# A change to a kernel

A Trainium2 kernel in raw Bass. Each change is traced through the code before it is run; then its result is given, and at the end why.

## The inputs

From the reference program:

~~~python
kernel_name = 'mk_sandwich_d1_jaxref_r4_d6cbc8'
~~~

The reference program's inputs, by name, type and shape:

~~~text
L0_attn_x: float32 [4, 1024, 256]
L0_attn_W_in: float32 [512, 256]
L0_attn_conv_w: float32 [256, 3]
L0_attn_W_x: float32 [96, 256]
L0_attn_W_dt: float32 [256, 64]
L0_attn_b_dt: float32 [256]
L0_attn_A_log: float32 [256, 16]
L0_attn_D_param: float32 [256]
L0_attn_W_C: float32 [256, 16]
L0_attn_W_out: float32 [256, 256]
L0_ffn_gate_w: float32 [8, 256]
L0_ffn_W1: float32 [8, 256, 1024]
L0_ffn_b1: float32 [8, 1024]
L0_ffn_W2: float32 [8, 1024, 256]
L0_ffn_b2: float32 [8, 256]
L0_ffn_sW1: float32 [256, 1024]
L0_ffn_sb1: float32 [1024]
L0_ffn_sW2: float32 [1024, 256]
L0_ffn_sb2: float32 [256]
~~~

## The kernel

This version passes the check below. Parts that the changes do not touch are left out, as marked.

~~~python
import itertools
from contextlib import ExitStack
import concourse.bass as bass
from concourse import mybir
T, D, F, E, NB, TB = 4096, 256, 1024, 8, 4, 1024
NC, TC = 8, 512
NTOK = T // 128
ROUND_END = [3, 5, 8]
NR = len(ROUND_END)
ROUND = [range(4 * a, 4 * b) for a, b in zip([0] + ROUND_END, ROUND_END)]
WIDE = max(map(len, ROUND))
TILES = [-(-(2 * TC * n - E * 255) // 256) for n in ROUND_END]
# ... lines 13 to 22 left out
NA, NS = 9, 8
# ... lines 24 to 26 left out
NGEN, NALL = 5, 8
# ... lines 28 to 35 left out
ROUTED = routed_order()
def round_of(group):
    kind, m = group
    return NR - 1 if kind == "d" else next(r for r in range(NR) if m < TILES[r])
def units(group):
    kind, m = group
    return [m] if kind == "t" else [NT + 2 * m, NT + 2 * m + 1]
def columns(group):
    kind, m = group
# ... lines 45 to 50 left out
def timetable():
    rows, groups, agenda = [], [], []
    use, posted, open_uses = itertools.count(), set(), set()
    now, room_for, listed = [0], [NGEN], [0]
    def say(*row):
        rows.append(row)
        if row[0] in TAKING:
            open_uses.add(row[-1])
        elif row[0] in GIVING:
            open_uses.discard(used(row[0], row[1:]))
# ... lines 61 to 72 left out
    def normalised(kind, i, split):
        say("stats", kind, i)
        yield
        yield
        say("normal", kind, i, split)
        yield
        yield
    def crossed(step, i):
# ... lines 81 to 84 left out
        say(step + "_out", i, 0, g0)
        yield
# ... lines 87 to 114 stand in the diff
        yield
        say("dbc_out", i, d)
        yield
        say("dt", i, 0, t0)
# ... lines 119 to 130 left out
        yield
        yield
# ... lines 133 to 141 stand in the diff
        while decayed[0] < min(m, 32 * NC):
            say("decay", *divmod(decayed[0], 32))
# ... lines 144 to 264 left out
    def take(group):
        groups.append(group)
        return len(groups) - 1
# ... lines 268 to 381 left out
    use = itertools.count()
# ... lines 383 to 458 left out
GIVING = {"xT_out", "nT_out", "xc_out", "z_out", "dbc_out", "dt_sum", "yadd", "gated", "lg_out",
          "place", "turn_out", "up_out", "down_out"}
TOP, WEIGH, PLACE = 14, 3, 7
CARRIES = 10
# ... lines 463 to 476 stand in the diff
        return "yadd", 2 * i + n + 1
    if step == "wout":
        return "gated", 2 * i + n + 1
# ... lines 480 to 489 left out
def banks():
    where, turns, before, held, last, at, size = {}, {}, {}, set(), {}, -1, NGEN
# ... lines 492 to 494 left out
        elif step in TAKING and a[-1] not in where:
# ... lines 496 to 506 left out
        elif step in GIVING:
            held.discard(where[used(step, a)])
    return where, turns, before
PLAN, GROUPS = timetable()
EMPTIED = {row[-1]: e for row in PLAN if (e := emptied(row[0], row[1:]))}
BANK, TURN, BEFORE = banks()
# ... lines 513 to 517 left out
SLOT = {(row[1], row[2]): row[3] for row in PLAN if row[0] == "fetch"}
# ... lines 519 to 529 left out
    return value, [slot[True, k] for k in range(NY)]
# ... lines 531 to 537 stand in the diff
    x1_d = nc.dram_tensor("x1_d", [T, D], f32, kind="Internal").ap()
    xn_d = nc.dram_tensor("xn_d", [T, D], f32, kind="Internal").ap()
    acc_d = nc.dram_tensor("acc_d", [T + 128, D], f32, kind="Internal").ap()
    list_d = nc.dram_tensor("list_d", [LROWS * 128, 3], f32, kind="Internal").ap()
    lists = list_d.rearrange("(r p) w -> p r w", p=128)
    with ExitStack() as ctx:
        at = [nc.sbuf_base + -nc.sbuf_base % 32]
        def put(name, shape, dt=f32):
            n = 2 if dt == bf16 else 4
            for s in shape[1:]:
                n *= s
            a = nc.alloc_sbuf_tensor_at(name, shape, dt, offset=at[0]).ap()
            at[0] += n + -n % 32
            return a
        def sem(name):
            return ctx.enter_context(nc.semaphore(name))
        def rows8(a):
            return a.rearrange("(j p) d -> p j d", p=128)
        C = put("C", [128, CW])
        SEL = put("SEL", [96, 16], bf16)
        ident, tri, ones = C[:, CI:CI + 128], C[:, CT:CT + 128], C[:, CO:CO + 8]
        iom8, iota = C[:, CM8:CM8 + 8], C[:, CIOTA:CIOTA + MOST]
        filled, begun = C[:, CBASE:CBASE + 8], C[:, CFIRST:CFIRST + 8]
        mhalf, eps = C[:, CMH:CMH + 4], C[:, CEP:CEP + 1]
        VAL = put("VAL", [128, 64, 3])
        wxz = put("wxz", [128, 2, 512])
        wx = put("wx", [128, 2, 128])
        wdt = put("wdt", [128, 256])
        wout = put("wout", [128, 2, 256])
        wg = put("wg", [128, 2, 8])
        cw = put("cw", [128, 2, 3])
        bdt = put("bdt", [128, 2])
        nea = put("nea", [128, 2, 16])
# ... lines 571 to 586 left out
        fi = put("fi", [128, 8], i32)
# ... lines 588 to 597 stand in the diff
        hT = [put(f"hT{i}", [128, 8, 256]) for i in range(2)]
# ... lines 599 to 608 left out
        xnb = put("xnb", [128, 4, 256])
        bp32 = xnb[0:64, 0:2, :].rearrange("p j d -> p (j d)")
        xnT = put("xnT", [128, 2, 512])
        xs = [put(f"xs{i}", [128, 2, 512]) for i in range(2)]
        dts = [put(f"dts{i}", [128, 2, 512]) for i in range(2)]
        us = [put(f"us{i}", [128, 2, 512]) for i in range(2)]
        zs = [put(f"zs{i}", [128, 4, 256]) for i in range(2)]
# ... lines 616 to 622 stand in the diff
        nb = put("nb", [128, 4, 256])
        yb = nb.rearrange("p (c j) d -> p c (j d)", c=2)
# ... lines 625 to 630 stand in the diff
        more = at[0]
        bb1 += [put(f"bb1{i}", [128, 8]) for i in (2, 3)]
        bb2 += [put(f"bb2{i}", [128, D]) for i in (2, 3)]
        X1 = [put(f"X1{n}", [128, 2, 256]) for n in range(16)]
        assert at[0] <= SBUF_END
        at[0] = weights
        ACC = [put(f"ACC{n}", [128, 2, 256]) for n in range(16)]
        assert at[0] <= kept
        PSUM = ctx.enter_context(nc.psum_tensor("psum", [128, 8 * 512], f32))
        PS = [PSUM[:, 512 * i:512 * i + 512] for i in range(8)]
# ... lines 641 to 646 stand in the diff
            sem(n) for n in ("edge_mv", "edge_normal", "edge_turned", "edge_copied", "edge_xc", "edge_done"))
        statd = {k: sem(f"stats{k}_done") for k in (1, 2, 3, 4)}
        rstd = {k: sem(f"rstd{k}_done") for k in (1, 2, 3, 4)}
        nmd = {k: sem(f"nm{k}_done") for k in (1, 2, 3, 4)}
        norma = {k: sem(f"normal{k}_by_act") for k in (1, 2, 3, 4)}
        normv = {k: sem(f"normal{k}_by_dve") for k in (1, 2, 3, 4)}
        xT_out, z_out = sem("xT_out"), sem("z_out")
# ... lines 654 to 660 stand in the diff
        ymul, yadd, gated = sem("ymul"), sem("yadd"), sem("gated")
        x1p, x1v = sem("x1_by_pool"), sem("x1_by_dve")
        got_xr = [sem(f"got_xr{i}") for i in range(2)]
        st_x1, st_xn = sem("stored_x1"), sem("stored_xn")
        nT_out, lg_out = sem("nT_out"), sem("lg_out")
        up_out, gelu, down_out = sem("up_out"), sem("gelu"), sem("down_out")
# ... lines 667 to 670 left out
        got_g = [sem(f"got_g{i}") for i in range(2)]
        got_w = {w: [sem(f"got_{w}{i}") for i in range(4)] for w in ("w1", "w2")}
        turn_out = sem("turn_out")
        st_y, st_sh = ([sem(f"stored_{k}{i}") for i in range(NY)] for k in "ys")
        got_l = [sem(f"got_l{i}") for i in range(NC)]
        got_acc = [sem(f"got_acc{i}") for i in range(NC)]
# ... lines 677 to 683 stand in the diff
        def xrows(i):
            return x[i // 2][TC * (i % 2):TC * (i % 2) + TC, :]
        def act_normals(kind, i):
            return 4 * (i + 1) - (2 if i >= (0 if kind == 1 else NC - 1) else 0)
# ... lines 688 to 690 left out
        def wait_ids(eng, group):
            n = SET_OF[group]
# ... lines 693 to 698 stand in the diff
            def take(g):
                if BEFORE[g] is not None:
                    name, value = BEFORE[g]
                    eng.wait_ge(emptying[name], value)
                return bank(g)
            for step, *a in PLAN:
# ... lines 705 to 738 stand in the diff
                    for j in range(2):
                        for k in range(2):
                            t = eng.matmul(ps[:, 256 * j:256 * j + 256],
                                           xnT[:, k, 128 * (2 * q + j):128 * (2 * q + j) + 128],
                                           wxz[:, k, 256:512], start=k == 0, stop=k == 1)
                    t.then_inc(full[BANK[g]], 1)
                elif step == "dbc":
                    i, g = a
# ... lines 747 to 753 stand in the diff
                elif step == "dt":
                    i, c, g = a
                    ps = take(g)
# ... lines 757 to 763 stand in the diff
                    i, n = a
# ... lines 765 to 773 left out
                elif step == "cmat":
                    i, c, g = a
                    ps = take(g)
                    eng.matmul(ps, wc[:, 128 * c:128 * c + 128], dbc[i % 2][96:112, :],
                               start=True, stop=True).then_inc(full[BANK[g]], 1)
                elif step == "wout":
                    i, q, g = a
# ... lines 781 to 786 stand in the diff
                                           yb[:, k, 128 * (2 * q + j):128 * (2 * q + j) + 128],
                                           wout[:, k, :], start=k == 0, stop=k == 1)
                    t.then_inc(full[BANK[g]], 1)
# ... lines 790 to 887 left out
        def _(eng):
# ... lines 889 to 896 left out
            def apply(kind, i):
                eng.wait_ge(nmd[kind], i + 1)
                for j in (1, 3):
                    eng.tensor_scalar(into(kind, i, j), of(kind, i, j), rs[kind][i % 2][:, j:j + 1],
                                      nm[kind][i % 2][:, j:j + 1], ALU.mult, ALU.add).then_inc(normv[kind], 1)
            read = None
# ... lines 903 to 909 left out
            def over_j(v, n=8):
                return v.unsqueeze(1).to_broadcast([128, n, 8])
            def best(score, m, oh, w):
                one(top, eng.reduce_max(m[:, 0:w], score, axis=AX.X))
                one(top, eng.tensor_tensor(eq[:, 0:w, :], score, over_e(m[:, 0:w], w), ALU.is_equal))
# ... lines 915 to 933 stand in the diff
                        elif kind == 2 and j == 0:
                            eng.wait_ge(gated, 2 * b + 2)
# ... lines 936 to 948 left out
                    i.then_inc(statd[kind], 1)
                    eng.wait_ge(statd[kind], 2 * b + 1)
                    if b >= 2:
                        eng.wait_ge(nmd[kind], b - 1)
                    for j in range(n):
# ... lines 954 to 961 stand in the diff
                                                 ALU.mult, ALU.mult).then_inc(edge_mv, 1)
# ... lines 963 to 973 stand in the diff
                    eng.scalar_tensor_tensor(dts[i % 2][:, c, :], bank(g), 1e-5, dts[i % 2][:, c, :],
                                             ALU.add, ALU.add).then_inc(dt_done, 1)
                elif step == "mult":
# ... lines 977 to 986 left out
                elif step == "scan":
# ... lines 988 to 991 left out
                    if n:
                        s = 30 * i + k - 2
                        to = S[:, s % NS, :]
                        if s >= NS:
# ... lines 996 to 998 left out
                                eng.wait_ge(carried, CARRIES * (j // 2) + 3 + last // 4)
# ... lines 1000 to 1005 stand in the diff
                    else:
                        first = 0.0
                    eng.tensor_tensor_scan(to, A[m % NA], BB[(m // 2) % 2] if c else UB, first,
                                           ALU.mult, ALU.add).then_inc(scan, 1)
# ... lines 1010 to 1148 left out
                elif step == "result":
                    i, = a
                    for q in range(2):
# ... lines 1152 to 1158 left out
                        eng.tensor_tensor(X1[n], X1[n], ACC[n], ALU.add).then_inc(resd, 1)
        @block.scalar
        def _(eng):
            def exp_ln():
                eng.preload_act_table_set("natural_log_exp_and_others")
            def evacuate(g):
# ... lines 1165 to 1176 stand in the diff
                    for j in act_tiles(both):
                        if kind == 4:
# ... lines 1179 to 1195 stand in the diff
                    if i >= 2 and c == 0:
# ... lines 1197 to 1203 stand in the diff
                    ps = evacuate(g)
                    if i >= 2 and q == 0:
                        eng.wait_ge(gated, 2 * (i - 1))
                    eng.copy(zs[i % 2][:, 2 * q:2 * q + 2, :], ps.rearrange("p (j d) -> p j d", j=2)).then_inc(z_out, 1)
                elif step == "silu":
                    i, = a
                    if i == 0:
                        eng.wait_ge(edge_x, 1)
                        eng.copy(edge, PS[1][:, 0:16].rearrange("p (c t) -> p c t", c=2)).then_inc(edge_done, 1)
                        eng.wait_ge(edge_done, 1)
                    for c in range(2):
                        e, t, k = (i - 1, 0, 0) if i % 2 else (i + 1, 511, 2)
                        eng.wait_ge(conv, 4 * i + 2 * c + 2)
                        eng.activation(xs[i % 2][:, c, t:t + 1], edge[:, c, e:e + 1], ACT.Identity,
# ... lines 1218 to 1232 stand in the diff
                elif step == "mid_out":
                    i, = a
                    eng.wait_ge(mid, i + 1)
                    eng.copy(bst[i % 2][0:64, :], bp32).then_inc(mid_out, 1)
                elif step == "low_out":
                    i, = a
                    eng.wait_ge(low, i + 1)
                    eng.copy(bst[i % 2][0:32, :], bp32[0:32, :]).then_inc(low_out, 1)
                elif step == "dt_out":
                    i, c, g = a
# ... lines 1243 to 1255 stand in the diff
                        eng.activation(bank(gs[c]), bank(gs[c]), ACT.Ln, bias=1.0).then_inc(softp, 1)
# ... lines 1257 to 1266 stand in the diff
                elif step == "nT_out":
                    i, c, g = a
                    ps = evacuate(g)
# ... lines 1270 to 1282 left out
                elif step == "up_out":
# ... lines 1284 to 1289 left out
                    if kind == "d":
# ... lines 1291 to 1293 left out
                        for f in range(4):
                            t = eng.activation(hT[n % 2][:, f0 + f, 128 * k:128 * k + 128], ps[:, 128 * f:128 * f + 128],
                                               fn, bias=bb1[SLOT["w1", unit]][:, f0 + f:f0 + f + 1])
                    else:
                        bias = sb1t
                        if kind == "t":
                            wait_weights(eng, "w1", what[0])
                            bias = bb1[SLOT["w1", what[0]]]
                        elif n == 0 and u == 0:
                            eng.wait_ge(got_s, 64)
                        for f in range(2):
                            t = eng.activation(hT[n % 2][:, 2 * u + f, :], ps[:, 256 * f:256 * f + 256], fn,
                                               bias=bias[:, 2 * u + f:2 * u + f + 1])
                    t.then_inc(up_out, 1)
                elif step == "gelu":
                    n, last = a
                    eng.wait_ge(up_out, 4 * n + 4)
                    eng.activation(hT[n % 2], hT[n % 2], ACT.Gelu).then_inc(gelu, 1)
                    if last:
# ... lines 1313 to 1326 stand in the diff
                        eng.wait_ge(norma[kind], act_normals(kind, b - 2))
                    eng.tensor_scalar(r, mv[kind][b % 2][:, :, 1], 1e-5, None, ALU.add).then_inc(rstd[kind], 1)
                    eng.tensor_scalar(m, mv[kind][b % 2][:, :, 0], -1.0, None, ALU.mult).then_inc(rstd[kind], 1)
                    eng.wait_ge(rstd[kind], 3 * b + 1)
# ... lines 1331 to 1364 stand in the diff
                    s = 30 * i + k - 2
                    eng.wait_ge(scan, 32 * i + k + 1)
                    if i % 2 == 0 and n == 0:
                        eng.tensor_copy(carry[:, k:k + 1], S0[i % 2][c][:, 511:512]).then_inc(carried, 1)
                    elif i % 2 == 0 and (k % 4 == 1 or k == 31):
                        first = k - (k - 2) % 4
                        at = (s - (k - first)) % NS
                        eng.tensor_copy(carry[:, first:k + 1].unsqueeze(2),
                                        S[:, at:at + k + 1 - first, 511:512]).then_inc(carried, 1)
                    if n:
                        to, of = S0[i % 2][c], S[:, s % NS, :]
# ... lines 1376 to 1413 left out
                elif step == "scatter":
                    n, = a
                    eng.wait_ge(down_out, n + 1)
                    at, r = ROUTED.index(GROUPS[n]), round_of(GROUPS[n])
# ... lines 1418 to 1432 left out
        def _(eng):
            def load_x(i):
                if i:
                    eng.wait_ge(low_out, i)
# ... lines 1437 to 1459 stand in the diff
            eng.dma_start(sb2t, sb2.unsqueeze(0).to_broadcast([128, D])).then_inc(got_s, 16)
            eng.dma_start(VAL, vals.rearrange("p (n w) -> p n w", w=3)).then_inc(got_val, 16)
# ... lines 1462 to 1551 left out
def kernel(**inputs):
# ... lines 1553 to 1557 left out
    def a(name):
        return np.ascontiguousarray(inputs[name])
    def t(name):
        return np.ascontiguousarray(np.asarray(inputs[name]).T)
# ... lines 1562 to 1575 left out
    pads = np.zeros((LROWS * 128, 3), np.int32)
    pads[:, 1] = T + np.arange(LROWS * 128) % 128
    sel = np.zeros((96, 16), ml_dtypes.bfloat16)
# ... lines 1579 to 1588 stand in the diff
        "b1": np.ascontiguousarray(np.asarray(inputs[Fp + "b1"]).reshape(E, 8, 128).transpose(0, 2, 1)),
# ... lines 1590 to 1598 left out
    build(nc, out=out, **aps)
    r = run(nc, [arrays], core_ids=[0])
    return r.results[0]["out"]
~~~

## The check

Each version is built for the chip and then run in the instruction-level simulator with its race detector on. The run must end, and the outputs must be finite and agree with the reference within bounds. A version can fail by a data race, a semaphore race, a deadlock, NaN or inf, wrong values, a read of memory that it has not written, or a refusal by the build. The simulator fills memory that was never written with NaN and refuses most reads of bytes that still belong to an earlier tile.

## Change 1, to the kernel above

~~~diff
--- before.py
+++ after.py
@@ -87,28 +87,48 @@
         say(step + "_out", i, 1, g1)
         yield
     def prep(i):
-        yield from normalised(1, i, i == 0)
+        if i:
+            say("normal", 1, i, False)
+            yield
+            yield
+        else:
+            yield from normalised(1, 0, True)
         yield from crossed("xT", i)
         x0, x1, z0, z1 = (next(use) for _ in range(4))
         say("xc", i, 0, x0)
         yield
-        say("xc", i, 1, x1)
-        say("xc_out", i, 0, x0)
-        yield
-        say("z", i, 0, z0)
-        say("conv", i, 0)
-        say("xc_out", i, 1, x1)
-        yield
-        say("z", i, 1, z1)
-        say("conv", i, 1)
-        say("z_out", i, 0, z0)
-        yield
-        say("z_out", i, 1, z1)
-        yield
-        say("silu", i)
-        yield
-        yield
-        yield
+        if i:
+            say("xc", i, 1, x1)
+            say("xc_out", i, 0, x0)
+            yield
+            say("z", i, 0, z0)
+            say("conv", i, 0, x0)
+            say("xc_out", i, 1, x1)
+            yield
+            say("z", i, 1, z1)
+            say("conv", i, 1, x1)
+            say("z_out", i, 0, z0)
+            yield
+            say("z_out", i, 1, z1)
+            yield
+            say("silu", i)
+            yield
+            yield
+            yield
+        else:
+            say("stats_x", 1)
+            say("stats_x", 2)
+            say("xc", i, 1, x1)
+            say("z", i, 0, z0)
+            say("z", i, 1, z1)
+            for c, x in enumerate((x0, x1)):
+                say("xc_out", i, c, x)
+                say("conv", i, c, x)
+            say("silu", i)
+            say("z_out", i, 0, z0)
+            say("z_out", i, 1, z1)
+            for n in (3, 4):
+                say("stats_x", n)
         d, t0, t1 = (next(use) for _ in range(3))
         say("dbc", i, d)
         yield
@@ -133,9 +153,13 @@
         yield
         if i + 1 < NC:
             say("load_x", i + 1)
-        say("dt_sum", i, 0, t0)
-        say("dt_sum", i, 1, t1)
-        say("u", i)
+        if not i:
+            for n in (5, 6, 7):
+                say("stats_x", n)
+            say("scale_x")
+        for c, t in enumerate((t0, t1)):
+            say("dt_sum", i, c, t)
+            say("u", i, c)
         yield
     decayed = [0]
     def decay_until(m):
@@ -463,14 +487,16 @@
 SELECTED = [19 * (r + 1) for r in range(NR)] + [19 * NR + 16]
 def used(step, a):
     return a[2] if step == "up_out" else a[-1]
+def taps(i, c):
+    return 6 * i + 3 * c - 1 if i else c + 1
 def emptied(step, a):
     i, n = (*a, 0, 0)[:2]
     if step in ("xT", "nT", "z"):
         return step + "_out", 2 * i + n + 1
     if step == "xc":
-        return "xc_out", 6 * i + 3 * n + 3
+        return ("xc_out", taps(i, n)) if i else ("conv", 2 * n + 2)
     if step == "dbc":
-        return "bp_out", i + 1
+        return ("bp_out", i + 1) if i else ("mid", 1)
     if step == "dt":
         return "dt_done", 2 * i + n + 1
     if step == "cmat":
@@ -531,7 +557,7 @@
 STORED, ALL_STORED = stored()
 def act_tiles(split):
     return (0, 2) if split else range(4)
-def build(nc, x, W_inT, conv_w, W_xT, W_dtT, b_dt, A_log, D_param, W_CT, W_outT, gate_wT,
+def build(nc, x, x_edge, W_inT, conv_w, W_xT, W_dtT, b_dt, A_log, D_param, W_CT, W_outT, gate_wT,
           W1, b1, W2, b2, sW1, sb1, sW2, sb2, cst, sel, vals, pads, out):
     f32, bf16, i32, u32 = mybir.dt.float32, mybir.dt.bfloat16, mybir.dt.int32, mybir.dt.uint32
     ALU, ACT, AX = mybir.AluOpType, mybir.ActivationFunctionType, mybir.AxisListType
@@ -588,10 +614,12 @@
         ff_, av, te, ts, vv, dv, xx = (put(f"e{i}", [128, 8]) for i in range(7))
         ef, ad = put("ef", [128, MOST]), put("ad", [128, MOST])
         stats = put("stats", [128, 4, 6])
-        mv = {k: [put(f"mv{k}{i}", [128, 4, 2]) for i in range(2)] for k in (1, 2, 3, 4)}
-        scale = put("scale", [128, 4, 2, 2, 4])
-        rs = {k: [scale[:, k - 1, i, 0, :] for i in range(2)] for k in (1, 2, 3, 4)}
-        nm = {k: [scale[:, k - 1, i, 1, :] for i in range(2)] for k in (1, 2, 3, 4)}
+        mv = {k: [put(f"mv{k}{i}", [128, 4, 2]) for i in range(2)] for k in (2, 3, 4)}
+        scale = put("scale", [128, 3, 2, 2, 4])
+        rs = {k: [scale[:, k - 2, i, 0, :] for i in range(2)] for k in (2, 3, 4)}
+        nm = {k: [scale[:, k - 2, i, 1, :] for i in range(2)] for k in (2, 3, 4)}
+        first_mv, first_scale = put("mv1", [128, NC, 4, 2]), put("scale1", [128, 2, NC, 4])
+        mv[1], rs[1], nm[1] = ([t[:, i] for i in range(NC)] for t in (first_mv, first_scale[:, 0], first_scale[:, 1]))
         edge = put("edge", [128, 2, 8])
         carry = put("carry", [128, 32])
         nT = [put(f"nT{i}", [128, 2, 512]) for i in range(3)]
@@ -616,7 +644,9 @@
         dbc = [put(f"dbc{i}", [128, 512]) for i in range(2)]
         bst = [put(f"bst{i}", [96, 512], bf16) for i in range(2)]
         wc = nc.alloc_sbuf_tensor_at("wc", [128, 256], f32, offset=at[0] - 1024).ap()[96:112, :]
+        decays = at[0]
         A = [put(f"A{i}", [128, 512]) for i in range(NA)]
+        states = at[0]
         S0 = [[put(f"Ssum{i}{c}", [128, 512]) for c in range(2)] for i in range(2)]
         S = put("S", [128, NS, 512])
         gb = put("gb", [128, 4, 256])
@@ -625,6 +655,11 @@
         assert at[0] <= SBUF_END
         at[0] = weights
         hx, hxT = put("hx", [128, 256]), put("hxT", [128, 2, 8])
+        at[0] = decays
+        xa = [put(f"xa{i}", [128, 4, 256]) for i in range(1, 5)]
+        assert at[0] <= states
+        at[0] = states
+        xa = [None] + xa + [put(f"xa{i}", [128, 4, 256]) for i in range(5, NC)]
         at[0] = kept
         w1 += [put(f"w1{i}", [128, 2, F]) for i in (2, 3)]
         w2 += [put(f"w2{i}", [128, 8, D]) for i in (2, 3)]
@@ -641,6 +676,7 @@
         BB, UB = PS[0:2], PS[2]
         full = [sem(f"full{i}") for i in range(NALL)]
         got_x = [sem(f"got_x{i}") for i in range(2)]
+        got_xa, got_cw, got_wo = [sem(f"got_xa{i}") for i in range(NC)], sem("got_cw"), sem("got_wo")
         got_hx, got_c, got_wx, got_v, got_s = sem("got_hx"), sem("got_c"), sem("got_wx"), sem("got_v"), sem("got_s")
         nea_exp, nea_neg = sem("nea_exp"), sem("nea_neg")
         edge_mv, edge_n, edge_t, edge_tc, edge_x, edge_done = (
@@ -654,7 +690,7 @@
         xc_out, conv, edged, xs_done, zs_done = (sem(n) for n in ("xc_out", "conv", "edged", "xs_done", "zs_done"))
         dbc_out, bp_out, mid, mid_out, low, low_out = (
             sem(n) for n in ("dbc_out", "bp_out", "less_high", "mid_out", "less_mid", "low_out"))
-        dt_out, softp, dt_done = sem("dt_out"), sem("softplus"), sem("dt_done")
+        dt_out, relu, softp, dt_done = sem("dt_out"), sem("relu"), sem("softplus"), sem("dt_done")
         u_done = sem("u_done")
         spread, decay, mult, scan, nsum = sem("spread"), sem("decay"), sem("mult"), sem("scan"), sem("nsum")
         carried = sem("carried")
@@ -677,7 +713,7 @@
         resd = sem("result")
         st_out = [sem(f"stored_out{i}") for i in range(4)]
         emptying = {"xT_out": xT_out, "nT_out": nT_out, "xc_out": xc_out, "z_out": z_out,
-                    "bp_out": bp_out, "dt_done": dt_done, "yadd": yadd, "gated": gated, "lg_out": lg_out,
+                    "bp_out": bp_out, "conv": conv, "mid": mid, "dt_done": dt_done, "yadd": yadd, "gated": gated, "lg_out": lg_out,
                     "place": place, "turn_out": turn_out, "up_out": up_out, "down_out": down_out, "scan": scan}
         def bank(g):
             return PS[(3 + BANK[g]) % 8]
@@ -693,6 +729,20 @@
             eng.wait_ge(got_id[n], 16 * sum(len(units(g)) for g in SETS[n]))
         def wait_weights(eng, w, unit):
             eng.wait_ge(got_w[w][SLOT[w, unit]], 32 * FILLED[w, unit])
+        def less_high(eng, i):
+            eng.wait_ge(dbc_out, i + 1)
+            eng.wait_ge(bp_out, i + 1)
+            eng.wait_ge(xT_out, 2 * i + 2)
+            eng.tensor_tensor(bp32, dbc[i % 2][0:64, :], bst[i % 2][0:64, :], ALU.subtract).then_inc(mid, 1)
+        def less_mid(eng, i):
+            eng.wait_ge(mid_out, i + 1)
+            eng.tensor_tensor(bp32[0:32, :], bp32[0:32, :], bst[i % 2][0:32, :], ALU.subtract).then_inc(low, 1)
+        def times_x(eng, i, c):
+            eng.wait_ge(dt_done, 2 * i + c + 1)
+            eng.wait_ge(xs_done, 2 * i + c + 1)
+            if i >= 2:
+                eng.wait_ge(mult, 32 * (i - 1))
+            eng.tensor_tensor(us[i % 2][:, c, :], dts[i % 2][:, c, :], xs[i % 2][:, c, :], ALU.mult).then_inc(u_done, 1)
         block = ctx.enter_context(nc.Block())
         @block.tensor
         def _(eng):
@@ -705,34 +755,35 @@
                 if step == "xT":
                     i, c, g = a
                     ps = take(g)
+                    if c == 0:
+                        eng.wait_ge(norma[1], act_normals(1, i))
+                        if i == 0:
+                            eng.wait_ge(normv[1], 2)
+                            eng.wait_ge(got_c, 16)
+                    for j in range(4):
+                        t = eng.transpose(ps[:, 128 * j:128 * j + 128], xnb[:, j, 128 * c:128 * c + 128], ident)
+                    t.then_inc(full[BANK[g]], 1)
+                elif step == "xc":
+                    i, c, g = a
+                    ps = take(g)
                     if i == c == 0:
-                        eng.wait_ge(got_c, 48)
                         eng.wait_ge(edge_n, 1)
                         for cc in range(2):
                             t = eng.transpose(PS[0][:, 8 * cc:8 * cc + 8], hx[0:8, 128 * cc:128 * cc + 128],
                                               ident[0:8, 0:8])
                         t.then_inc(edge_t, 1)
-                    if c == 0:
-                        eng.wait_ge(norma[1], act_normals(1, i))
-                        if i == 0:
-                            eng.wait_ge(normv[1], 2)
-                    for j in range(4):
-                        t = eng.transpose(ps[:, 128 * j:128 * j + 128], xnb[:, j, 128 * c:128 * c + 128], ident)
+                        eng.wait_ge(got_cw, 32)
+                    eng.wait_ge(xT_out, 2 * i + 2)
+                    for k in range(2):
+                        t = eng.matmul(ps, wxz[:, k, 128 * c:128 * c + 128], xnT[:, k, :], start=k == 0, stop=k == 1)
                     t.then_inc(full[BANK[g]], 1)
-                elif step == "xc":
-                    i, c, g = a
-                    if i == c == 0:
+                    if i == 0 and c == 1:
                         eng.wait_ge(edge_tc, 1)
                         for cc in range(2):
                             for k in range(2):
                                 t = eng.matmul(PS[1][:, 8 * cc:8 * cc + 8], wxz[:, k, 128 * cc:128 * cc + 128],
                                                hxT[:, k, :], start=k == 0, stop=k == 1)
                         t.then_inc(edge_x, 1)
-                    ps = take(g)
-                    eng.wait_ge(xT_out, 2 * i + 2)
-                    for k in range(2):
-                        t = eng.matmul(ps, wxz[:, k, 128 * c:128 * c + 128], xnT[:, k, :], start=k == 0, stop=k == 1)
-                    t.then_inc(full[BANK[g]], 1)
                 elif step == "z":
                     i, q, g = a
                     ps = take(g)
@@ -747,7 +798,7 @@
                     ps = take(g)
                     eng.wait_ge(xs_done, 2 * i + 2)
                     if i == 0:
-                        eng.wait_ge(got_wx, 128)
+                        eng.wait_ge(got_wx, 16)
                     for k in range(2):
                         t = eng.matmul(ps, wx[:, k, :], xs[i % 2][:, k, :], start=k == 0, stop=k == 1)
                     t.then_inc(full[BANK[g]], 1)
@@ -757,7 +808,7 @@
                     if c == 0:
                         eng.wait_ge(dbc_out, i + 1)
                         if i == 0:
-                            eng.wait_ge(got_v, 128)
+                            eng.wait_ge(got_v, 96)
                     eng.matmul(ps, wdt[:, 128 * c:128 * c + 128], dbc[i % 2],
                                start=True, stop=True).then_inc(full[BANK[g]], 1)
                 elif step == "spread":
@@ -781,6 +832,8 @@
                     ps = take(g)
                     if q == 0:
                         eng.wait_ge(yadd, 2 * i + 2)
+                        if i == 0:
+                            eng.wait_ge(got_wo, 32)
                     for j in range(2):
                         for k in range(2):
                             t = eng.matmul(ps[:, 256 * j:256 * j + 256],
@@ -915,19 +968,10 @@
                 one(top, eng.tensor_tensor(eq[:, 0:w, :], eq[:, 0:w, :], over_j(iom8, w), ALU.mult))
                 one(top, eng.tensor_reduce(ix[:, 0:w], eq[:, 0:w, :], axis=AX.X, op=ALU.min))
                 one(top, eng.tensor_tensor(oh, over_e(ix[:, 0:w], w), over_j(iom8, w), ALU.is_equal))
-            eng.wait_ge(got_c, 48)
             for step, *a in PLAN:
                 if step == "stats":
                     kind, b = a
                     n = 4
-                    if kind == 1 and b == 0:
-                        eng.wait_ge(got_hx, 64)
-                        eng.bn_stats(stats[0:8, 0, :], hx[0:8, :]).then_inc(edge_mv, 1)
-                        eng.wait_ge(edge_mv, 1)
-                        eng.bn_aggr(mv[4][0][0:8, 0, :], stats[0:8, 0, :]).then_inc(edge_mv, 1)
-                        eng.wait_ge(edge_mv, 2)
-                        eng.tensor_scalar(rs[4][0][0:8, 0:1], mv[4][0][0:8, 0, 1:2], eps[0:8], None,
-                                          ALU.add).then_inc(edge_mv, 1)
                     for j in range(n):
                         if kind == 1 and j % 2 == 0:
                             eng.wait_ge(got_x[j // 2], 16 * (b + 1))
@@ -954,8 +998,35 @@
                         i = eng.bn_aggr(mv[kind][b % 2][:, j, :], stats[:, j, :])
                     i.then_inc(statd[kind], 1)
                     read = statd[kind], 2 * b + 2
+                    if kind == 1:
+                        eng.wait_ge(got_hx, 16)
+                        eng.wait_ge(*read)
+                        eng.bn_stats(stats[0:8, 0, :], hx[0:8, :]).then_inc(edge_mv, 1)
+                        eng.wait_ge(edge_mv, 1)
+                        eng.bn_aggr(mv[4][0][0:8, 0, :], stats[0:8, 0, :]).then_inc(edge_mv, 1)
+                        eng.wait_ge(edge_mv, 2)
+                        eng.tensor_scalar(rs[4][0][0:8, 0:1], mv[4][0][0:8, 0, 1:2], 1e-5, None,
+                                          ALU.add).then_inc(edge_mv, 1)
+                        read = edge_mv, 2
+                elif step == "stats_x":
+                    b, = a
+                    eng.wait_ge(got_xa[b], 16)
+                    eng.wait_ge(*read)
+                    for j in range(4):
+                        i = eng.bn_stats(stats[:, j, :], xa[b][:, j, :])
+                    i.then_inc(statd[1], 1)
+                    eng.wait_ge(statd[1], 2 * b + 1)
+                    for j in range(4):
+                        i = eng.bn_aggr(mv[1][b][:, j, :], stats[:, j, :])
+                    i.then_inc(statd[1], 1)
+                    read = statd[1], 2 * b + 2
                 elif step == "normal":
                     kind, b, both = a
+                    if both:
+                        if kind == 3:
+                            eng.wait_ge(st_xn, 16 * b)
+                            eng.wait_ge(nT_out, 2 * b)
+                        apply(kind, b)
                     if kind == 1 and b == 0:
                         eng.wait_ge(edge_mv, 4)
                         eng.scalar_tensor_tensor(nm[4][0][0:8, 0:1], mv[4][0][0:8, 0, 0:1], -1.0, rs[4][0][0:8, 0:1],
@@ -963,11 +1034,38 @@
                         eng.wait_ge(edge_mv, 5)
                         eng.tensor_scalar(hx[0:8, :], hx[0:8, :], rs[4][0][0:8, 0:1], nm[4][0][0:8, 0:1],
                                           ALU.mult, ALU.add).then_inc(edge_n, 1)
-                    if both:
-                        if kind == 3:
-                            eng.wait_ge(st_xn, 16 * b)
-                            eng.wait_ge(nT_out, 2 * b)
-                        apply(kind, b)
+                elif step == "conv":
+                    i, c, g = a
+                    if i == 0:
+                        p = xs[0][:, c, :]
+                        eng.wait_ge(xc_out, taps(0, c))
+                        eng.scalar_tensor_tensor(p[:, 1:512], bank(g)[:, 0:511], cw[:, c, 0:1], p[:, 1:512],
+                                                 ALU.mult, ALU.add).then_inc(conv, 1)
+                        eng.wait_ge(conv, 2 * c + 1)
+                        eng.scalar_tensor_tensor(p[:, 0:511], bank(g)[:, 1:512], cw[:, c, 2:3], p[:, 0:511],
+                                                 ALU.mult, ALU.add).then_inc(conv, 1)
+                elif step == "dbc_out":
+                    i, g = a
+                    if i == 0:
+                        eng.wait_ge(full[BANK[g]], TURN[g])
+                        eng.tensor_copy(dbc[0], bank(g)).then_inc(dbc_out, 1)
+                elif step == "mid":
+                    i, = a
+                    if i == 0:
+                        less_high(eng, i)
+                elif step == "low":
+                    i, = a
+                    if i == 0:
+                        less_mid(eng, i)
+                elif step == "dt_out":
+                    i, c, g = a
+                    if i == 0:
+                        eng.wait_ge(full[BANK[g]], TURN[g])
+                        eng.tensor_scalar(dts[0][:, c, :], bank(g), bdt[:, c:c + 1], 0.0, ALU.add, ALU.max).then_inc(relu, 1)
+                elif step == "u":
+                    i, c = a
+                    if i == 0:
+                        times_x(eng, i, c)
                 elif step == "dt_sum":
                     i, c, g = a
                     eng.wait_ge(softp, 4 * i + 3 + c)
@@ -1000,6 +1098,8 @@
                             eng.wait_ge(nsum, 30 * j + last + 1)
                     else:
                         to = S0[i % 2][c]
+                        if m == 0:
+                            eng.wait_ge(statd[1], 2 * NC)
                     if i % 2:
                         eng.wait_ge(carried, CARRIES * (i // 2) + (k + 1 if k < 2 else 3 + (k - 2) // 4))
                         first = carry[:, k:k + 1]
@@ -1165,12 +1265,15 @@
                 eng.wait_ge(full[BANK[g]], TURN[g])
                 return bank(g)
             exp_ln()
-            eng.wait_ge(got_v, 128)
+            eng.wait_ge(got_v, 96)
             eng.activation(nea, nea, ACT.Exp).then_inc(nea_exp, 1)
             for step, *a in PLAN:
                 if step == "normal":
                     kind, b, both = a
-                    eng.wait_ge(nmd[kind], b + 1)
+                    eng.wait_ge(nmd[kind], min(b, 1) + 1 if kind == 1 else b + 1)
+                    if kind == 1:
+                        for q in range(2):
+                            eng.wait_ge(got_x[q], 16 * (b + 1))
                     if kind == 3 and b:
                         eng.wait_ge(st_xn, 16 * b)
                         eng.wait_ge(nT_out, 2 * b)
@@ -1179,17 +1282,18 @@
                             of = to = ACC[2 * b + j // 2][:, j % 2, :]
                         else:
                             of, to = {1: xnb, 2: gb, 3: gb}[kind][:, j, :], {1: xnb, 2: gb, 3: nb}[kind][:, j, :]
-                        eng.activation(to, of, ACT.Identity, bias=nm[kind][b % 2][:, j:j + 1],
-                                       scale=rs[kind][b % 2][:, j:j + 1]).then_inc(norma[kind], 1)
+                        n = b if kind == 1 else b % 2
+                        eng.activation(to, of, ACT.Identity, bias=nm[kind][n][:, j:j + 1],
+                                       scale=rs[kind][n][:, j:j + 1]).then_inc(norma[kind], 1)
                 elif step == "xT_out":
                     i, c, g = a
-                    if i == c == 0:
-                        eng.wait_ge(edge_t, 1)
-                        eng.copy(hxT, PS[0][:, 0:16].rearrange("p (c t) -> p c t", c=2)).then_inc(edge_tc, 1)
                     ps = evacuate(g)
                     if i and c == 0:
                         eng.wait_ge(z_out, 2 * i)
                     eng.copy(xnT[:, c, :], ps).then_inc(xT_out, 1)
+                    if i == 0 and c == 1:
+                        eng.wait_ge(edge_t, 1)
+                        eng.copy(hxT, PS[0][:, 0:16].rearrange("p (c t) -> p c t", c=2)).then_inc(edge_tc, 1)
                 elif step == "xc_out":
                     i, c, g = a
                     ps = evacuate(g)
@@ -1197,7 +1301,7 @@
                         eng.wait_ge(u_done, 2 * (i - 1))
                         eng.wait_ge(yadd, 2 * (i - 1))
                         eng.wait_ge(mult, 32 * (i - 1))
-                    for k, to in [(1, xs[i % 2]), (0, us[i % 2]), (2, dts[i % 2])]:
+                    for k, to in [(1, xs[i % 2]), (0, us[i % 2]), (2, dts[i % 2])][:None if i else 1]:
                         eng.activation(to[:, c, :], ps, ACT.Identity, scale=cw[:, c, k:k + 1]).then_inc(xc_out, 1)
                 elif step == "z_out":
                     i, q, g = a
@@ -1218,15 +1322,17 @@
                                        bias=xs[i % 2][:, c, t:t + 1], scale=cw[:, c, k:k + 1]).then_inc(edged, 1)
                         eng.wait_ge(edged, 2 * i + c + 1)
                         eng.activation(xs[i % 2][:, c, :], xs[i % 2][:, c, :], ACT.Silu).then_inc(xs_done, 1)
-                    eng.wait_ge(z_out, 2 * i + 2)
-                    eng.activation(zs[i % 2], zs[i % 2], ACT.Silu).then_inc(zs_done, 1)
+                    for j in range(2) if i == 1 else [i] if i else []:
+                        eng.wait_ge(z_out, 2 * j + 2)
+                        eng.activation(zs[j % 2], zs[j % 2], ACT.Silu).then_inc(zs_done, 1)
                     exp_ln()
                 elif step == "dbc_out":
                     i, g = a
                     ps = evacuate(g)
                     if i >= 2:
                         eng.wait_ge(ymul, 2 * (i - 1))
-                    eng.copy(dbc[i % 2], ps).then_inc(dbc_out, 1)
+                    if i:
+                        eng.copy(dbc[i % 2], ps).then_inc(dbc_out, 1)
                     if i >= 2:
                         eng.wait_ge(mult, 32 * (i - 1))
                     eng.copy(bst[i % 2], ps[0:96, :]).then_inc(bp_out, 1)
@@ -1243,13 +1349,16 @@
                     ps = evacuate(g)
                     if c == 0 and i >= 2:
                         eng.wait_ge(u_done, 2 * (i - 1))
-                    eng.activation(dts[i % 2][:, c, :], ps, ACT.Relu, bias=bdt[:, c:c + 1]).then_inc(dt_out, 1)
-                    eng.wait_ge(dt_out, 4 * i + 2 * c + 1)
+                    if i:
+                        eng.activation(dts[i % 2][:, c, :], ps, ACT.Relu, bias=bdt[:, c:c + 1]).then_inc(dt_out, 1)
+                        eng.wait_ge(dt_out, 4 * i + 2 * c - 1)
+                    else:
+                        eng.wait_ge(relu, c + 1)
                     eng.activation(ps, ps, ACT.Abs, bias=bdt[:, c:c + 1]).then_inc(dt_out, 1)
                 elif step == "softplus":
                     i, *gs = a
                     for c in range(2):
-                        eng.wait_ge(dt_out, 4 * i + 2 * c + 2)
+                        eng.wait_ge(dt_out, 4 * i + 2 * c if i else c + 1)
                         eng.activation(bank(gs[c]), bank(gs[c]), ACT.Exp, scale=-1.0).then_inc(softp, 1)
                     for c in range(2):
                         eng.wait_ge(softp, 4 * i + c + 1)
@@ -1257,10 +1366,11 @@
                 elif step == "decay":
                     i, k = a
                     m, n, c = 32 * i + k, k // 2, k % 2
-                    if k == 0:
-                        eng.wait_ge(dt_done, 2 * i + 2)
-                        if i == 0:
+                    if n == 0:
+                        eng.wait_ge(dt_done, 2 * i + c + 1)
+                        if i == c == 0:
                             eng.wait_ge(nea_neg, 1)
+                            eng.wait_ge(statd[1], 2 * NC)
                     if m >= NA:
                         eng.wait_ge(scan, m - NA + 1)
                     eng.activation(A[m % NA], dts[i % 2][:, c, :], ACT.Exp, scale=nea[:, c, n:n + 1]).then_inc(decay, 1)
@@ -1313,14 +1423,10 @@
                         exp_ln()
         @block.gpsimd
         def _(eng):
-            eng.wait_ge(got_c, 48)
+            eng.wait_ge(got_c, 16)
             for step, *a in PLAN:
                 if step == "stats":
                     kind, b = a
-                    if kind == 1 and b == 0:
-                        eng.wait_ge(edge_mv, 3)
-                        eng.tensor_tensor(rs[4][0][0:8, 0:1], rs[4][0][0:8, 0:1], mhalf[0:8, 0:1],
-                                          ALU.pow).then_inc(edge_mv, 1)
                     r, m = rs[kind][b % 2], nm[kind][b % 2]
                     eng.wait_ge(statd[kind], 2 * b + 2)
                     if b >= 2:
@@ -1331,34 +1437,41 @@
                     eng.tensor_tensor(r, r, mhalf, ALU.pow).then_inc(rstd[kind], 1)
                     eng.wait_ge(rstd[kind], 3 * b + 3)
                     eng.tensor_tensor(m, m, r, ALU.mult).then_inc(nmd[kind], 1)
-                    if kind == 1 and b == 0:
+                    if kind == 1:
+                        eng.wait_ge(edge_mv, 3)
+                        eng.tensor_tensor(rs[4][0][0:8, 0:1], rs[4][0][0:8, 0:1], mhalf[0:8, 0:1],
+                                          ALU.pow).then_inc(edge_mv, 1)
                         eng.wait_ge(nea_exp, 1)
                         eng.tensor_scalar(nea, nea, -1.0, None, ALU.mult).then_inc(nea_neg, 1)
+                elif step == "scale_x":
+                    r, m = first_scale[:, 0, 1:, :], first_scale[:, 1, 1:, :]
+                    eng.wait_ge(statd[1], 2 * NC)
+                    eng.tensor_scalar(r, first_mv[:, 1:, :, 1], 1e-5, None, ALU.add).then_inc(rstd[1], 1)
+                    eng.tensor_scalar(m, first_mv[:, 1:, :, 0], -1.0, None, ALU.mult).then_inc(rstd[1], 1)
+                    eng.wait_ge(rstd[1], 4)
+                    eng.tensor_tensor(r, r, mhalf.unsqueeze(1).to_broadcast([128, NC - 1, 4]), ALU.pow).then_inc(rstd[1], 1)
+                    eng.wait_ge(rstd[1], 6)
+                    eng.tensor_tensor(m, m, r, ALU.mult).then_inc(nmd[1], 1)
                 elif step == "mid":
                     i, = a
-                    eng.wait_ge(bp_out, i + 1)
-                    eng.wait_ge(xT_out, 2 * i + 2)
-                    eng.tensor_tensor(bp32, dbc[i % 2][0:64, :], bst[i % 2][0:64, :], ALU.subtract).then_inc(mid, 1)
+                    if i:
+                        less_high(eng, i)
                 elif step == "low":
                     i, = a
-                    eng.wait_ge(mid_out, i + 1)
-                    eng.tensor_tensor(bp32[0:32, :], bp32[0:32, :], bst[i % 2][0:32, :], ALU.subtract).then_inc(low, 1)
+                    if i:
+                        less_mid(eng, i)
                 elif step == "conv":
+                    i, c, g = a
+                    if i:
+                        p = xs[i % 2][:, c, :]
+                        eng.wait_ge(xc_out, taps(i, c))
+                        eng.tensor_tensor(p[:, 1:512], us[i % 2][:, c, 0:511], p[:, 1:512], ALU.add).then_inc(conv, 1)
+                        eng.wait_ge(conv, 4 * i + 2 * c + 1)
+                        eng.tensor_tensor(p[:, 0:511], dts[i % 2][:, c, 1:512], p[:, 0:511], ALU.add).then_inc(conv, 1)
+                elif step == "u":
                     i, c = a
-                    p = xs[i % 2][:, c, :]
-                    eng.wait_ge(xc_out, 6 * i + 3 * c + 3)
-                    eng.tensor_tensor(p[:, 1:512], us[i % 2][:, c, 0:511], p[:, 1:512], ALU.add).then_inc(conv, 1)
-                    eng.wait_ge(conv, 4 * i + 2 * c + 1)
-                    eng.tensor_tensor(p[:, 0:511], dts[i % 2][:, c, 1:512], p[:, 0:511], ALU.add).then_inc(conv, 1)
-                elif step == "u":
-                    i, = a
-                    for c in range(2):
-                        eng.wait_ge(dt_done, 2 * i + c + 1)
-                        eng.wait_ge(xs_done, 2 * i + c + 1)
-                        if i >= 2:
-                            eng.wait_ge(mult, 32 * (i - 1))
-                        eng.tensor_tensor(us[i % 2][:, c, :], dts[i % 2][:, c, :], xs[i % 2][:, c, :],
-                                          ALU.mult).then_inc(u_done, 1)
+                    if i:
+                        times_x(eng, i, c)
                 elif step == "scan":
                     i, k = a
                     n, c = k // 2, k % 2
@@ -1437,23 +1550,21 @@
                 for q in range(2):
                     eng.dma_start(xnb[:, 2 * q:2 * q + 2, :], rows8(xrows(i))[:, 2 * q:2 * q + 2, :]).then_inc(got_x[q], 16)
             load_x(0)
-            for s in range(NB):
-                eng.dma_start(hx[2 * s:2 * s + 2, :], x[s][TC - 1:TC + 1, :]).then_inc(got_hx, 16)
             eng.dma_start(C, cst).then_inc(got_c, 16)
-            eng.dma_start(cw, conv_w.rearrange("(c p) k -> p c k", p=128)).then_inc(got_c, 16)
-            eng.dma_start(wxz, W_inT.rearrange("(c p) e -> p c e", p=128)).then_inc(got_c, 16)
-            wxv = W_xT.rearrange("(c p) e -> p c e", p=128)
-            for k in range(4):
-                eng.dma_start(wx[:, :, 32 * k:32 * k + 16], wxv[:, :, (80 if k == 3 else 64):][:, :, 0:16]).then_inc(got_wx, 16)
-                eng.dma_start(wx[:, :, 32 * k + 16:32 * k + 32], wxv[:, :, 16 * k:16 * k + 16]).then_inc(got_wx, 16)
+            eng.dma_start(hx[0:8, :], x_edge).then_inc(got_hx, 16)
+            eng.dma_start(cw, conv_w.rearrange("(c p) k -> p c k", p=128)).then_inc(got_cw, 16)
+            eng.dma_start(wxz, W_inT.rearrange("(c p) e -> p c e", p=128)).then_inc(got_cw, 16)
+            eng.dma_start(nea, A_log.rearrange("(c p) n -> p c n", p=128)).then_inc(got_v, 16)
+            eng.dma_start(wx, W_xT.rearrange("(c p) e -> p c e", p=128)).then_inc(got_wx, 16)
             eng.dma_start(wdt, W_dtT).then_inc(got_v, 16)
             eng.dma_start(wc, W_CT).then_inc(got_v, 16)
             eng.dma_start(bdt, b_dt).then_inc(got_v, 16)
-            eng.dma_start(nea, A_log.rearrange("(c p) n -> p c n", p=128)).then_inc(got_v, 16)
             eng.dma_start(SEL, sel).then_inc(got_v, 16)
             eng.dma_start(Dp, D_param).then_inc(got_v, 16)
-            eng.dma_start(wout, W_outT.rearrange("(c p) e -> p c e", p=128)).then_inc(got_v, 16)
-            eng.dma_start(wg, gate_wT.rearrange("(c p) e -> p c e", p=128)).then_inc(got_v, 16)
+            for i in range(1, NC):
+                eng.dma_start(xa[i], rows8(xrows(i))).then_inc(got_xa[i], 16)
+            eng.dma_start(wout, W_outT.rearrange("(c p) e -> p c e", p=128)).then_inc(got_wo, 16)
+            eng.dma_start(wg, gate_wT.rearrange("(c p) e -> p c e", p=128)).then_inc(got_wo, 16)
             eng.dma_start(s1, sW1.rearrange("(c p) f -> p c f", p=128)).then_inc(got_s, 16)
             eng.dma_start(s2, sW2.rearrange("(c p) h -> p c h", p=128)).then_inc(got_s, 16)
             eng.dma_start(sb1t, sb1).then_inc(got_s, 16)
@@ -1579,10 +1690,13 @@
     for g in range(3):
         sel[32 * g:32 * g + 16] = np.eye(16)
     A, Fp = "L0_attn_", "L0_ffn_"
+    x_edge = np.ascontiguousarray(np.asarray(inputs[A + "x"])[:, TC - 1:TC + 1, :]).reshape(8, D)
+    W_xT = t(A + "W_x")
+    W_xT = np.concatenate([W_xT[:, b:b + 16] for k in range(4) for b in ((80 if k == 3 else 64), 16 * k)], axis=1)
     W_dtT = np.zeros((4, 2, 16, D), np.float32)
     W_dtT[:, 1] = t(A + "W_dt").reshape(4, 16, D)
     arrays = {
-        "x": a(A + "x"), "W_inT": t(A + "W_in"), "conv_w": a(A + "conv_w"), "W_xT": t(A + "W_x"),
+        "x": a(A + "x"), "W_inT": t(A + "W_in"), "conv_w": a(A + "conv_w"), "W_xT": np.ascontiguousarray(W_xT), "x_edge": x_edge,
         "W_dtT": W_dtT.reshape(128, D), "b_dt": cols("L0_attn_b_dt"), "A_log": a(A + "A_log"), "D_param": cols("L0_attn_D_param"),
         "W_CT": t(A + "W_C"), "W_outT": t(A + "W_out"), "gate_wT": t(Fp + "gate_w"),
         "W1": a(Fp + "W1"),
~~~

### Trace

1. The hunks, in order.
- `prep`: tile 0 keeps `normalised`, later tiles only say `normal`; new rows `stats_x` 1..7 and `scale_x`; `conv` carries its bank use; `u` is now per c.
- `taps` and `emptied`: banks of xc and dbc for tile 0.
- Buffers: `mv`/`scale` reshaped, `first_mv`, `first_scale`, `xa[1..7]` over A and over S0/S.
- Semaphores: `got_xa`, `got_cw`, `got_wo`, `relu`; helpers `less_high`, `less_mid`, `times_x`.
- PE: edge transposes and edge matmuls move; thresholds of got_c, got_wx, got_v change.
- DVE: edge statistics, `stats_x`, tile 0's conv, dbc copy, mid, low, relu, u.
- ACT: waits, counts, and silu of zs delayed to i == 1.
- Pool: `scale_x`; tile 0 work removed.
- Loads and host arrays: `x_edge`, permuted `W_xT`.

2. Tap counts. Tile 0 increments `xc_out` once per c: 1, 2, as `taps(0, c)` gives. Tile 1 adds three per c: 5, 8, and 6+0-1=5, 6+3-1=8. Tile 7: 41, 44, against 2+36+3=41. `conv` gets two per c everywhere, so `("conv", 2*n+2)` gives 2 and 4, and silu's `4*i+2*c+2` still fits.

3. dt counts. Tile 0 has only Abs increment `dt_out`: 1, 2, and softplus waits c+1. Tile 1, c=0: Relu gives 3 = 4+0-1, Abs gives 4 = `4*i+2*c`. Tile 7, c=1: 2+24+3=29 = 28+2-1. Abs writes the bank in place, and ACT first waits `relu` c+1, so the DVE read is over. DVE's later dt_sum waits softp, which follows that chain, so its read of dts is ordered too.

4. Statistics. `statd[1]` is 2 after stats(1,0). stats_x(1) waits 3 and leaves 4; stats_x(7) waits 15 and leaves 16 = 2*NC. The shared `stats` tile is guarded by `eng.wait_ge(*read)`; after the edge block `read = edge_mv, 2`, its last reader. Pool's rstd[1] is 3 after stats; scale_x makes 4, 5, waits 4, pow gives 6, waits 6, then nmd[1] becomes 2. ACT waits `min(b, 1) + 1`, so 1 then 2. norma[1] is 2+4i, matching act_normals. The slices `t[:, i]` give [128,4,2] and [128,4].

5. Could `xa` be overwritten or overwrite something? Four tiles take 16384 bytes of A's 18432; three take 12288 of the 24576 in S0 and S. The first decay, the writer of A, waits statd 16. The first scan, m == 0, waits 16 as well, and later scans follow on DVE. The DMAs are queued in the preamble, ahead of any planned load, so stats_x cannot starve. Closed for the printed accesses.

6. Edge path deadlock? PE xc(0,0) waits edge_n, increments edge_t, then waits xT_out 2. ACT does both xnT copies before waiting edge_t. PE xc(0,1) waits edge_tc after its own matmuls. edge_n needs edge_mv 4: DVE gives 1, 2, 3 and Pool gives 4 before Pool waits nea_exp. DVE's nm gives 5 and is awaited. No cycle. Of what the removed got_c wait on DVE covered, `eps` is replaced by 1e-5, and `cw` is now reached through got_cw, full and xc_out.

7. Load thresholds. got_v counts nea, wdt, wc, bdt, SEL, Dp: 96. got_wx is one DMA: 16. got_cw is cw and wxz: 32. got_wo is wout and wg: 32, waited at the first wout. The relu's bdt is ordered by PE's got_v wait before dt. The in-order PE queue carries wg's wait for later matmuls.

8. Semaphores with two incrementing engines. Pool's conv of tile 1 follows xc_out of tile 1, which ACT issues after silu(0) waited conv 4. Pool's mid of tile 1 follows bp_out 2, after ACT waited mid 1. ACT's dbc_out of tile 1 follows the same wait. For u_done, Pool's tile 1 needs dt_done 3 from DVE, behind DVE's u(0); intervening mult lines are left out. No mixed meeting is visible.

9. Tile 0's dbc bank. DVE waits full and does `eng.tensor_copy(dbc[0], bank(g))`; ACT waits the same full and does `eng.copy(bst[i % 2], ps[0:96, :])`. Nothing orders the two. Is this a conflict? Both are reads, so no data depends on their order, and the bank is refilled only after `("mid", 1)`, which waits both dbc_out and bp_out. The Trainium skill's PSUM page, however, says that a ScalarE read with a VectorE read on one bank and quadrant raises PSUM_COLLISION on the chip. The overlap is possible on silicon; whether the race detector counts two reads is not shown by the code. It remains the open risk.

10. DVE conv for tile 0: `p[:,1:512] += bank[0:511]*cw0`, then after conv 2c+1, `p[:,0:511] += bank[1:512]*cw2`. One PSUM tensor input, output aligned with in1, same arithmetic as the three-copy form. The silu on the edges comes after.

11. Delayed zs silu: at i == 1 the loop covers j = 0, 1 and adds two to zs_done. Tile 0's z_out rows follow its silu, so ordering is kept. The consumer needs prep(1) before tile 0's gating; the gating lines are left out. zs[0] is rewritten by z_out(2) only after gated 2.

12. bp32 on DVE: `less_high` waits xT_out 2, so PE's reads of xnb are over; load_x(1) waits low_out 1, which ACT raises after reading. Both inputs start at partition 0.

13. Host arrays. Each k adds 16 columns from 64 (80 for k=3) and 16 from 16k: 128 columns, as the eight DMAs placed them. x_edge takes rows 511 and 512 of four sequences: [8,256].

14. Space and bank plan. Padded growth is 192 bytes net for mv1 over the old pair of mv buffers (256-64) plus 256-64 for scales: 384 bytes; the total cannot be formed. Tile 0 holds x0, x1, z0, z1 at once, 4 of NGEN 5.

15. Forecast: the counts close in every printed place, and the alias of xa closes by `eng.wait_ge(statd[1], 2 * NC)`. The riskiest new access is the pair of unordered reads of the dbc bank; its data side closes by `less_high` waiting dbc_out and bp_out before the bank is reused. A bank conflict report would be the likely failure, but a pass is more probable.

Verdict before the run: it passes the check (chance of passing: 66 in 100).

### Result

The version failed with a data race.

~~~text
PsumBankConflict: PSUM bank conflict (core 0): Activation READ(psum) and the earlier DVE READ(psum) both use PSUM bank 4, partitions 0-31, and nothing orders them: the earlier instruction is DVE instruction #52 and engine Activation is only synchronized with DVE instructions through #35.
Prior Instruction I-3691 : DVE TensorCopy wait:S[full1]>=2 out=[dt.float32@dbc0_130_set:[[512, 128], [1, 512]]] in=[dt.float32@psum_set+2048:[[4096, 128], [1, 512]]]  update:S[dbc_out]++1
Current Instruction I-6964 : ACT TensorCopy wait:S[full1]>=2 out=[dt.bfloat16@bst0_132_set:[[512, 96], [1, 512]]] in=[dt.float32@psum_set+2048:[[4096, 96], [1, 512]]]  update:S[bp_out]++1
~~~

## Trying a fix

Step 9 found this pair: I-3691 is DVE's `dbc[0]` copy, I-6964 is ACT's `bst` copy. Both wait only `full1` at 2, and bank 4 is `PS[3 + 1]`. ACT must wait for `dbc_out`; its tile-0 branch lacks that wait. Other printed shared-bank reads are ordered.

~~~diff
--- before.py
+++ after.py
@@ -1334,4 +1334,6 @@
                     if i:
                         eng.copy(dbc[i % 2], ps).then_inc(dbc_out, 1)
+                    else:
+                        eng.wait_ge(dbc_out, 1)
                     if i >= 2:
                         eng.wait_ge(mult, 32 * (i - 1))
~~~

DVE's read now completes before ACT's begins, and `less_high` still waits for both before the bank is given back. `dbc_out` keeps its counts: ACT's tile-1 increment follows this wait. DVE's copy needs only `full` and its earlier steps, none of which printed waits for `bp_out` 1, so no cycle shows. No space is added. A later fault that the first one hid, perhaps in left-out lines, is the main risk. Chance of passing: 77 in 100.

The patched version passed the check.

The pass confirms that the missing order was the fault and that the added wait supplies it; the patched version was not run on a chip. It cures the fault and gives up only the overlap of the two reads. "ACT must wait for `dbc_out`" is too strong: DVE could instead wait `bp_out` 1 before its copy, since ACT's copy waits for nothing that DVE's copy gives. That was not tried.

## Why change 1 failed

The Trainium skill's page on PSUM makes two engines on one bank and quadrant at the same time conflict, reads against reads included. Before the change ACT made both reads of the dbc bank, so one in-order engine did all the reading of it. If the unordered copies overlap on a chip, the page gives PSUM_COLLISION, status 1004, and mostly wrong data for the readers; this kernel's overlap there was not run.

The trace in hindsight. Step 9 found the pair and cited the right rule, then left it as "whether the race detector counts two reads is not shown by the code". The check's text does not name bank conflicts, but two engines waiting on the same `full` value with nothing between them was enough to forecast a failure.

Step 9's "no data depends on their order" and step 15's "its data side closes by `less_high`" do not hold on a chip, where colliding readers mostly get wrong data. Those waits order both copies before the subtraction in `less_high` and before the bank's reuse, but not against each other, and they stand unchanged in the patched version.

To carry over. When a change moves one of two accesses to the same PSUM bank and quadrant to another engine, check that semaphores order the two, directly or through a chain; a shared wait on the producer does not, and two reads that overlap in time conflict as well.
